# A change to a kernel

A Trainium2 kernel in raw Bass for eight cores. Each change is traced through the code before it is run; then its result is given, and at the end why.

## The inputs

From the reference program:

~~~python
kernel_name = 'mk_pixart_seq_d2_seqx_r4_1ea5ff'
~~~

The reference program's inputs, by name, type and shape, before any split over the cores:

~~~text
x: float32 [4, 512, 256]
cond_1024: float32 [4, 256]
ctx_768: float32 [4, 64, 192]
L0_xcond_n1_w: float32 [256, 512]
L0_xcond_n1_b: float32 [512]
L0_xcond_n2_w: float32 [256, 512]
L0_xcond_n2_b: float32 [512]
L0_xcond_n3_w: float32 [256, 512]
L0_xcond_n3_b: float32 [512]
L0_xcond_q1: float32 [256, 1024]
L0_xcond_k1: float32 [256, 1024]
L0_xcond_v1: float32 [256, 1024]
L0_xcond_o1_w: float32 [1024, 256]
L0_xcond_o1_b: float32 [256]
L0_xcond_q2: float32 [256, 1024]
L0_xcond_k2: float32 [192, 1024]
L0_xcond_v2: float32 [192, 1024]
L0_xcond_o2_w: float32 [1024, 256]
L0_xcond_o2_b: float32 [256]
L0_xcond_ff_w1: float32 [256, 2048]
L0_xcond_ff_b1: float32 [2048]
L0_xcond_ff_w2: float32 [1024, 256]
L0_xcond_ff_b2: float32 [256]
L1_xcond_ln1_w: float32 [256]
L1_xcond_ln1_b: float32 [256]
L1_xcond_g1_w: float32 [256, 256]
L1_xcond_g1_b: float32 [256]
L1_xcond_b1_w: float32 [256, 256]
L1_xcond_b1_b: float32 [256]
L1_xcond_ln2_w: float32 [256]
L1_xcond_ln2_b: float32 [256]
L1_xcond_g2_w: float32 [256, 256]
L1_xcond_g2_b: float32 [256]
L1_xcond_b2_w: float32 [256, 256]
L1_xcond_b2_b: float32 [256]
L1_xcond_sa_wq: float32 [256, 1024]
L1_xcond_sa_wkv: float32 [256, 2048]
L1_xcond_sa_wo: float32 [1024, 256]
L1_xcond_sa_bo: float32 [256]
L1_xcond_ca_lnc_w: float32 [192]
L1_xcond_ca_lnc_b: float32 [192]
L1_xcond_ca_wq: float32 [256, 1024]
L1_xcond_ca_wkv: float32 [192, 2048]
L1_xcond_ca_wo: float32 [1024, 256]
L1_xcond_ca_bo: float32 [256]
L1_xcond_ff_w1: float32 [256, 1024]
L1_xcond_ff_b1: float32 [1024]
L1_xcond_ff_w2: float32 [1024, 256]
L1_xcond_ff_b2: float32 [256]
~~~

## The kernel

This version passes the check below. Parts that the changes do not touch are left out, as marked.

~~~python
import concourse.bass as bass
import numpy as np
from concourse import mybir
from contextlib import ExitStack
F32 = mybir.dt.float32
F32R = mybir.dt.float32r
ALU = mybir.AluOpType
ACT = mybir.ActivationFunctionType
AX = mybir.AxisListType
CORES = 8
B, N, D = 4, 512, 256
H, DH = 16, 64
J, DC = 64, 192
P = 128
PER_BATCH = CORES // B
OWN = N // PER_BATCH
HALF = N // 2
HT = HALF // P
TT = N // P
JT = N // P
KT = D // P
HP = H // 2
CP = DC // 2
FT = 4 * D // P
EPS = 1e-5
SCALE = DH ** -0.5
CHUNK = 1024
# ... lines 28 to 37 left out
TURN_BANKS = [4, 5]
CROSS_TURN_BANKS = [2, 3]
O_BANK, PROJ_BANK = 6, 7
FF_BANKS = [0, 1, 7, 6]
CTX1_BANKS = [2, 3]
V0_BANKS = [6, 4, 5, 6, 7, 6, 7, 6]
V1_BANKS = [0, 1, 2, 3] * 2
def out_bank(k, t):
    if k % 3 == 0:
        return PROJ_BANK if k == 3 and t == 0 else t
    return (CROSS_TURN_BANKS if k == 1 and t >= HT else LN_BANKS)[t % HT]
# ... lines 49 to 54 stand in the diff
    if k == 4 and g >= 2:
        return LN_BANKS[g - 2]
    return O_BANK if g == 1 else PROJ_BANK
def self_o_bank(k, g):
    return PROJ_BANK if k == 0 and g == 2 * HP - 2 else O_BANK
def cross_o_bank(k, g):
    return PROJ_BANK if (g % 2 if k == 4 else g == HP - 2) else O_BANK
class Signals:
    pass
class Chunk:
    pass
def build(nc, a, out):
# ... lines 67 to 71 left out
    def sem(name):
        return ctx.enter_context(nc.semaphore(name))
# ... lines 74 to 87 left out
    h_t = sb("h_t", [P, KT, HALF])
    h = parts("h", [P, KT, N])
    inner = parts("inner", [P, HP, N])
    probs = sb("probs", [P, 4, N])
    neg_max, sums, recips = (sb(n, [P, 32]) for n in ("neg_max", "sums", "recips"))
    stage = [sb(f"stage{i}", [P, CHUNK]) for i in range(SLOTS)]
    probs_t_or_rot = sb("probs_t_or_rot", [P, 2 * JT * N])
    v_or_q = sb("v_or_q", [P, JT * D * 4])
# ... lines 96 to 100 left out
    bank = [ctx.enter_context(nc.psum_tensor(f"bank{i}", [P, 512], F32)) for i in range(8)]
    def q_parts(par, nq):
        return [t[:, (2 * CHUNK + par * N):(2 * CHUNK + par * N) + nq] for t in qk_or_ff]
    def k_parts(par):
        return [t[:, (3 * CHUNK + par * N):(3 * CHUNK + par * N) + N] for t in qk_or_ff]
    def probs_t(nq):
        return probs_t_or_rot[:, 0:2 * JT * nq].rearrange("p (h j i) -> p h j i", h=2, j=JT)
# ... lines 108 to 111 left out
    v_all = v_or_q[:, :].rearrange("p (t c) -> p t c", t=JT)
    q_t = v_or_q[:, 0:HP * HALF].rearrange("p (s i) -> p s i", s=HP)
    q_sin_t = v_or_q[:, HP * HALF:2 * HP * HALF].rearrange("p (s i) -> p s i", s=HP)
# ... lines 115 to 125 left out
        sem(n) for n in ("ctx_steps", "ctx_std", "ctx_turned", "ctx_ready"))
    stats_done, aggr_done, rstd_steps, normed = (
        sem(n) for n in ("stats_done", "aggr_done", "rstd_steps", "normed"))
    turned, h_act, h_dve = sem("turned"), sem("h_act"), sem("h_dve")
    biased, out_done, x_updated = sem("biased"), sem("out_done"), sem("x_updated")
    sig = []
    for k, name in enumerate(SUBLAYERS):
        s = Signals()
        if k % 3 == 0:
            s.q_proj = sem(f"{name}_q_proj")
            s.k_proj = sem(f"{name}_k_proj")
            s.v_proj = sem(f"{name}_v_proj")
            s.v = sem(f"{name}_v")
            s.q_high = sem(f"{name}_q_high")
            s.k_high = sem(f"{name}_k_high")
            s.q = sem(f"{name}_q")
            s.k = sem(f"{name}_k")
            s.scores = sem(f"{name}_scores")
            s.neg_max = sem(f"{name}_neg_max")
            s.exp = sem(f"{name}_exp")
# ... lines 146 to 152 stand in the diff
            if k == 3:
                s.q_cos = sem(f"{name}_q_cos")
                s.k_cos = sem(f"{name}_k_cos")
                s.q_sin = sem(f"{name}_q_sin")
                s.k_sin = sem(f"{name}_k_sin")
                s.q_sum = sem(f"{name}_q_sum")
                s.k_sum = sem(f"{name}_k_sum")
        elif k % 3 == 1:
            s.ctx_k_proj = sem(f"{name}_ctx_k_proj")
# ... lines 162 to 164 left out
            s.q_proj = sem(f"{name}_q_proj")
# ... lines 166 to 169 left out
            s.exp = sem(f"{name}_exp")
            s.sums = sem(f"{name}_sums")
            s.recip = sem(f"{name}_recip")
            s.probs = {e: sem(f"{name}_probs_by_{e}") for e in ("dve", "pool")}
            s.probs_turned = sem(f"{name}_probs_turned")
            s.probs_t = sem(f"{name}_probs_t")
            s.o = sem(f"{name}_o")
            s.o_high = sem(f"{name}_o_high")
            s.inner = sem(f"{name}_inner")
            if k == 4:
                s.ctx_rot = sem(f"{name}_ctx_rot")
                s.k_swapped = sem(f"{name}_k_swapped")
        else:
            s.up = sem(f"{name}_up")
            s.gelu = sem(f"{name}_gelu")
            s.high = sem(f"{name}_high")
            s.inner = sem(f"{name}_inner")
# ... lines 187 to 192 stand in the diff
        return probs[:, 2 * (g % 2) if k == 1 else g, :]
    def cross_shifted(k, g):
        return probs[:, 2 * (g % 2) + 1 if k == 1 else g, :]
    def cross_normalise(engine, e, k, g):
        z, p = sig[k], cross_probs(k, g).rearrange("p (r j) -> p r j", j=J)
        of_unit = recips[:, 8 * (g % 4):8 * (g % 4) + 8].unsqueeze(2).to_broadcast([P, 8, J])
        engine.wait_ge(z.recip, g + 1)
        engine.tensor_tensor(p, p, of_unit, ALU.mult).then_inc(z.probs[e], 1)
    def norm_of(k, half):
# ... lines 202 to 205 left out
    def add_chunk(name, src, dst=None, at=0, free=None, rounds="pool", rests="pool", read=None):
        c = Chunk()
        c.name, c.src, c.index, c.slot = name, src, len(order), len(order) % SLOTS
        c.arrived = (staged[c.slot], 16 * (c.index // SLOTS + 1))
        c.width = src.shape[1]
        c.raw = stage[c.slot][0:src.shape[0], 0:c.width]
        c.split, c.free, c.rounds, c.rests = dst is not None, free, rounds, rests
        if c.split:
            c.high, c.low = (t[:, at * CHUNK:at * CHUNK + c.width] for t in dst)
            c.high_done = (rounded[rounds], 1 + sum(o.split and o.rounds == rounds for o in order))
            c.done = (split[rests], 1 + sum(o.split and o.rests == rests for o in order))
        else:
            c.done = read
# ... lines 219 to 239 left out
    for part in range(2):
        at = slice(part * CHUNK // 2, (part + 1) * CHUNK // 2)
# ... lines 242 to 247 left out
    add_qk(0, 2, (sig[0].q_proj, 2))
# ... lines 249 to 253 left out
    add_qk(0, 3, (sig[0].q_proj, 4))
# ... lines 255 to 258 left out
    add_ff0(0, (sig[0].q_proj, 6))
    add_ff0(1, (sig[0].q_proj, 8))
# ... lines 261 to 263 left out
    add_v(1, 0, (sig[1].q_proj, 6), rounds="act")
# ... lines 265 to 268 left out
    add_v(1, 1, (sig[1].q_proj, 8))
    add_qk(1, 0, (sig[2].up, FT + 2))
    add_qk(1, 1, (sig[2].up, FT + 4))
    add_qk(1, 2, (sig[3].k_proj, 2), rounds="act")
    add_qk(1, 3, (sig[3].k_proj, 4), rounds="act")
# ... lines 274 to 283 left out
    def tokens(half):
        return slice(half * HALF, half * HALF + HALF)
# ... lines 286 to 292 left out
    def full(t):
        return t[tuple(slice(None) for _ in t.shape)]
    @block.sync
    def _(sp):
        def load_x(half):
            sp.dma_start(x[:, half * HT:half * HT + HT, :],
                         a["x"][tokens(half), :].rearrange("(t p) d -> p t d", p=P))\
                .then_inc(x_arrived[half], 16)
        load_x(0)
        for c in order:
# ... lines 303 to 305 left out
            if c.index >= SLOTS:
                sp.wait_ge(*order[c.index - SLOTS].done)
            sp.dma_start(c.raw, c.src).then_inc(staged[c.slot], 16)
# ... lines 309 to 315 left out
    def _(pool):
        def pieces(width):
            return [slice(at, at + min(PIECE, width)) for at in range(0, width, PIECE)]
        def do_split(*names):
            for name in names:
# ... lines 321 to 332 left out
                ins.then_inc(c.done[0], 1)
# ... lines 334 to 358 left out
        def rotate_k(s):
            z = sig[3]
            pool.wait_ge(z.k_cos, 2 * (s + 1))
# ... lines 362 to 368 left out
        def rotate_q(s):
            z = sig[3]
            pool.wait_ge(z.q_cos, 2 * (s + 1))
            pool.tensor_tensor(rot_q[:, 1, :], rot_q[:, 1, :], rope_sin[:, 0:OWN], ALU.mult)\
# ... lines 373 to 408 left out
        for g in range(units):
            cross_normalise(pool, "pool", 1, g)
            do_split(*{0: ["out1_0"], 1: ["out1_1"], 2: ["ff0_2"], 3: ["ff0_3"], 4: ["v1_0"]}.get(g, []))
# ... lines 412 to 424 left out
        rest_at = {0: ["qk1_2"], 2: ["qk1_3"], 3: ["out3_0"], 4: ["out3_1"], 5: ["xq1_0"], 6: ["xq1_1"]}
        for s in range(HP):
# ... lines 427 to 429 left out
            do_split(*rest_at.get(s, []))
# ... lines 431 to 440 left out
    def _(pe):
        mm = pe.matmul
        PRODUCTS = ((0, 0), (1, 0), (0, 1))
        def mm_parts(to, weights, acts, low_done, acts_turned=False, begins=True, ends=True):
            steps = [(kt, w, y) for w, y in PRODUCTS for kt in range(len(weights))]
            for n, (kt, w, y) in enumerate(steps):
                if n == 2 * len(weights):
                    pe.wait_ge(*low_done)
                lhs, rhs = weights[kt][w], acts[kt][y]
                if acts_turned:
                    lhs, rhs = rhs, lhs
                ins = mm(to, lhs, rhs, start=(begins and n == 0),
                         stop=(ends and n == len(steps) - 1))
            return ins
        def keep_warm(n, to=IDLE_BANK):
            for i in range(n):
                pe.transpose(bank[to][:, 0:P], ident[:, :], ident[:, :])
# ... lines 458 to 470 left out
        def out_part(k, t, inners, low_done, **flags):
            at = slice(t * P, t * P + P)
            w = [p[:, :].rearrange("p (t c) -> p t c", t=HP) for p in out_w]
            return mm_parts(bank[out_bank(k, t)][:, 0:D], [[y[:, kt, :] for y in w] for kt in inners],
                            [[y[:, kt, at] for y in inner] for kt in inners], low_done, True, **flags)
        def out_begin(k, t, n, low_done):
            for c in range(2):
                pe.wait_ge(*chunks[f"out{k}_{c}"].done)
            out_part(k, t, range(n), low_done, ends=False)
        def out_end(k, t, n, low_done):
            out_part(k, t, range(n, HP), low_done, begins=False).then_inc(out_done, 1)
        def project(k, s, n, to, at_tokens, done=None):
            part = "ab"[s] if k == 0 and s < 2 else ""
            pe.wait_ge(*chunks[f"qk{k // 3}_{s // 2}{part}"].done)
            at = (s // 2 % 2) * CHUNK + (s % 2) * (CHUNK // 2) + n * KT * P
            ins = mm_parts(bank[to][:, at_tokens],
                           [[w[:, at + kt * P:at + kt * P + P] for w in qk_or_ff] for kt in range(KT)],
                           [[y[:, kt, at_tokens] for y in h] for kt in range(KT)],
                           h_low(norm_of(k, (at_tokens.stop - 1) // HALF)))
            if done:
                ins.then_inc(done, 1)
        def project_v(k, u, to):
            c, t = V_UNITS[k][u]
            pe.wait_ge(*chunks[f"v{k // 3}_{c}"].done)
            w = [p[:, c * CHUNK:c * CHUNK + CHUNK].rearrange("p (t c) -> p t c", t=KT)
                 for p in v_or_xq_w]
            mm_parts(bank[to][:, :], [[y[:, kt, :] for y in w] for kt in range(KT)],
                     [[y[:, kt, t * P:t * P + P] for y in h] for kt in range(KT)],
                     h_low(norm_of(k, t // HT)), True).then_inc(sig[k].v_proj, 1)
        def self_attention(k):
            z, nq, per = sig[k], QUERIES[k], QUERIES[k] // HALF
            def score(s, a, i):
                g = (s * per + a) * 4
                if g:
                    pe.wait_ge(z.exp, g - 4 + i + 2)
                it = 2 * a + i // 2
                for j, (lo, hi) in enumerate(((0, 0), (0, 1), (1, 0))):
# ... lines 508 to 510 left out
                        pe.wait_ge(z.k, s + 1)
                    for head in range(2):
                        r = slice(DH * head, DH * head + DH)
                        ins = mm(bank[SCORE_BANKS[i + head]][:, :],
                                 q_parts(s % 2, nq)[hi][r, it * P:it * P + P],
                                 k_parts(s % 2)[lo][r, :], start=(j == 0), stop=(j == 2))
                        if j == 2:
                            ins.then_inc(z.scores, 1)
            def turn(g, i):
# ... lines 520 to 534 stand in the diff
                        ins = mm(bank[self_o_bank(k, g)][DH * head:DH * head + DH, at],
                                 v_all[:, jt, c:c + DH], probs_t(nq)[:, head, jt, at],
                                 start=(jt == 0), stop=(jt == JT - 1))
                ins.then_inc(z.o, 1)
            def next_qk(s, n):
                if k == 0 and n == 1:
                    if s == 2:
                        pe.wait_ge(z.v, 2 * TT)
                    elif s > 2:
                        beside_read(s - 2)
                    project(k, s, 1, PROJ_BANK, slice(0, nq), z.k_proj)
                elif k == 0:
# ... lines 547 to 559 stand in the diff
                    if k == 3 and s == HP - 1:
                        pe.wait_ge(z.k_cos, 2 * HP)
                        inner_ready(k, 2)
                        out_begin(k, 0, 2, (z.inner, 2))
                    if a == 0:
                        pe.wait_ge(z.q_high, s + 1)
                        pe.wait_ge(z.k_high, s + 1)
                    if k == 3 and s == 0:
                        pe.wait_ge(z.v, 2 * TT - 2)
                    score(s, a, 0)
                    if k == 0 and g >= 2:
                        pe.wait_ge(*((z.v, 2 * TT) if g == 2 else (z.inner, g - 2)))
                        weigh(g - 2)
                    if k == 3 and s == HP - 1:
                        pe.wait_ge(z.inner, s - 2)
# ... lines 575 to 584 left out
                    score(s, a, 2)
                    if g:
                        turn(g - 1, 2)
                        turn(g - 1, 3)
                    if k == 0 and g == 0:
                        pe.wait_ge(z.k, 1)
                        project_v(k, 0, V0_BANKS[0])
                    if k == 0 and a == 0 and s + 1 < HP:
                        next_qk(s + 1, 0)
# ... lines 594 to 600 stand in the diff
                    if k == 0 and s == 0:
                        for u in range(max(4 * a, 1), 4 * a + 4):
                            if u >= 3:
                                pe.wait_ge(*((z.q, 2) if u == 4 else (z.v, 1 if u == 3 else u - 1)))
                            project_v(k, u, V0_BANKS[u])
                    elif k == 0 and a == 1:
                        pe.wait_ge(z.q, min(s + 2, HP))
                        beside(s)
            g = HP * per - 1
            if k == 0:
                def begin(t):
                    n = (HP - 1) * per + t // HT - 1
                    inner_ready(k, n)
                    out_begin(k, t, HP - 1, (z.inner, n))
                def end(t):
                    n = g + t // HT
                    inner_ready(k, n)
                    out_end(k, t, HP - 1, (z.inner, n))
                pe.wait_ge(z.exp, 4 * g + 2)
# ... lines 620 to 628 left out
                pe.wait_ge(z.exp, 4 * g + 4)
                begin(HT)
                pe.wait_ge(z.inner, g - 1)
# ... lines 632 to 636 left out
            else:
                n = HP - 2
                inner_ready(k, n)
                out_part(k, 0, range(2, n), (z.inner, n), begins=False, ends=False)
                pe.wait_ge(z.inner, g - 1)
# ... lines 642 to 644 left out
                pe.wait_ge(z.exp, 4 * g + 2)
                out_begin(k, 1, 2, (z.inner, n))
                turn(g, 2)
                turn(g, 3)
                out_part(k, 1, range(2, 4), (z.inner, n), begins=False, ends=False)
                pe.wait_ge(z.inner, g)
                weigh(g)
                out_part(k, 1, range(4, n), (z.inner, n), begins=False, ends=False)
                inner_ready(k, HP)
                for t in range(HT):
                    out_end(k, t, n, (z.inner, HP))
        def beside(s):
            if s == 6:
                pe.wait_ge(ctx_steps, 3)
                for c in range(2):
                    ins = pe.transpose(bank[PROJ_BANK][0:CP, P + c * J:P + c * J + J],
                                       ctx_norm[:, c * CP:c * CP + CP], ident[0:J, 0:J])
                ins.then_inc(ctx_turned, 1)
            if s in (2, 3):
                ctx_keys(0, s - 2, PROJ_BANK)
            if s in (4, 5):
                ctx_values(0, s - 4, PROJ_BANK)
# ... lines 667 to 674 left out
        def ctx_keys(layer, c, to):
# ... lines 676 to 678 left out
            for i in range(HP // 2):
                for kt in range(2):
                    ins = mm(bank[to][:, i * J:i * J + J], w[:, kt, i * P:i * P + P],
                             ctx_t[:, layer, kt, :], start=(kt == 0), stop=(kt == 1))
            ins.then_inc(sig[3 * layer + 1].ctx_k_proj, 1)
        def ctx_values(layer, c, to):
# ... lines 685 to 687 left out
            for kt in range(2):
                for head in range(2):
                    to_rows = bank[to][J * head:J * head + J, 0:HP // 2 * DH]
# ... lines 691 to 693 left out
        def front_q(k, g):
            p = 2 * (g % (HP // 2))
            half = g // (HP // 2)
            pe.wait_ge(*chunks[f"xq{k // 3}_{p // 4}"].done)
            to = cross_q_bank(k, g)
            for i in range(2):
                at = (p + i) * KT * P
                ins = mm_parts(bank[to][:, i * HALF:i * HALF + HALF],
                               [[w[:, at + kt * P:at + kt * P + P] for w in v_or_xq_w]
                                for kt in range(KT)],
                               [[y[:, kt, tokens(half)] for y in h] for kt in range(KT)],
                               h_low(norm_of(k, half)))
            ins.then_inc(sig[k].q_proj, 1)
        def cross_score(k, g):
# ... lines 708 to 713 left out
            for i in range(2):
                for it in range(HT):
                    at = (i * HT + it) * P
                    ins = mm(bank[g % 2][:, at:at + P], q_t[:, p + i, it * P:it * P + P],
                             k_diag[:, p + i, :], start=True, stop=(k == 1))
                    if k == 4:
                        ins = mm(bank[g % 2][:, at:at + P], q_sin_t[:, p + i, it * P:it * P + P],
                                 k_swapped[:, p + i, :], start=False, stop=True)
            ins.then_inc(z.scores, 1)
        def cross_turn(k, g):
            z = sig[k]
            pe.wait_ge(*cross_probs_done(k, g))
            if g >= 2:
                pe.wait_ge(z.probs_t, g - 1)
            elif k == 1:
# ... lines 729 to 732 left out
            ins.then_inc(z.probs_turned, 1)
        def cross_weigh(k, g):
            z, p = sig[k], 2 * (g % (HP // 2))
            pe.wait_ge(z.probs_t, g + 1)
            if k == 4 and g >= 2:
                pe.wait_ge(z.inner, g - 1)
            if k == 1 and g:
                pe.wait_ge(*((z.q, HP) if g == HP - 2 else (z.inner, min(g, HP - 2))))
            for i in range(2):
                ins = mm(bank[cross_o_bank(k, g)][:, i * HALF:i * HALF + HALF], v_diag[:, p + i, :],
                         cross_probs_t[:, g % 2, i * HALF:i * HALF + HALF], start=True, stop=True)
# ... lines 744 to 747 left out
        def up(k, n):
# ... lines 749 to 753 left out
            per = CHUNK // (each * KT * P)
            pe.wait_ge(*chunks[f"ff{k // 3}_{m // per}"].done)
            for i in range(each):
                at = (m * each + i) * KT * P
                ins = mm_parts(bank[FF_BANKS[n % 4]][:, i * HALF:i * HALF + HALF],
                               [[w[:, at + kt * P:at + kt * P + P] for w in qk_or_ff]
                                for kt in range(KT)],
                               [[y[:, kt, tokens(half)] for y in h] for kt in range(KT)],
                               h_low(norm_of(k, half)))
            ins.then_inc(z.up, 1)
        def inner_ready(k, n):
            pe.wait_ge(sig[k].high if k % 3 == 2 else sig[k].o_high, n)
        def out_tile(k, t, n):
            tiles_left, steps_left = (2, 1) if k % 3 == 1 else (3, 3)
            first = HP - tiles_left
            inner_ready(k, n - steps_left)
            out_begin(k, t, first, (sig[k].inner, n - steps_left))
            inner_ready(k, n)
            out_end(k, t, first, (sig[k].inner, n))
# ... lines 773 to 779 left out
        for half in range(2):
            h_ready(half)
            project(0, 0, 0, PROJ_BANK, tokens(half), half and sig[0].q_proj)
            project(0, 0, 1, O_BANK, tokens(half), half and sig[0].k_proj)
# ... lines 784 to 816 left out
        pe.wait_ge(sig[1].inner, units)
# ... lines 818 to 829 left out
                pe.wait_ge(x_updated, outs_before(1, 1) + c + 1)
                ctx_keys(1, c, CTX1_BANKS[c])
            if n in (11, 13):
                c = n // 2 - 5
                pe.wait_ge(sig[4].ctx_k, 2 * (c + 1))
                ctx_values(1, c, CTX1_BANKS[c])
        h_ready(6)
        for u in range(2 * TT):
            if u == 4:
                norm_turn(7)
                pe.wait_ge(sig[2].gated, 2 * FT)
                project(3, 0, 0, O_BANK, tokens(0), sig[3].q_proj)
                project(3, 0, 1, PROJ_BANK, tokens(0))
                h_ready(7)
                project(3, 0, 1, PROJ_BANK, tokens(1), sig[3].k_proj)
            if u == 6:
                pe.wait_ge(sig[3].q_cos, 2)
                project(3, 1, 0, O_BANK, tokens(0), sig[3].q_proj)
            if u == 7:
                pe.wait_ge(sig[3].k_cos, 2)
                project(3, 1, 1, PROJ_BANK, slice(0, N), sig[3].k_proj)
            if u >= 4:
                pe.wait_ge(sig[3].v, u - 3)
            elif u < 2:
                pe.wait_ge(sig[2].gated, 2 * FT - 3 + u)
            else:
                pe.wait_ge(sig[4].ctx_v, u - 1)
            project_v(3, u, V1_BANKS[u])
            if u == 0:
# ... lines 859 to 874 left out
        for t in range(HT):
            out_begin(4, t, 2, (sig[4].inner, 1))
# ... lines 877 to 882 left out
        for t in range(HT):
            out_part(4, t, range(2, 6), (sig[4].inner, units - 1), begins=False, ends=False)
            inner_ready(4, units)
            out_end(4, t, 6, (sig[4].inner, units))
# ... lines 887 to 894 left out
    def _(act):
        act.dma_start(ident[:, :], a["ident"]).then_inc(ident_in, 16)
        act.dma_start(cond_and_vec[:, :], a["cond_and_vec"]).then_inc(vectors_in, 16)
        def do_round(*names):
            for name in names:
                c = chunks[name]
                act.wait_ge(*c.arrived)
                if c.free:
                    act.wait_ge(*c.free)
                act.activation(c.high, c.raw, ACT.Copy).then_inc(c.high_done[0], 1)
        def sum_ada_0():
            for by, c in (("dve", 0), ("dve", 1), ("pool", 2), ("pool", 3)):
                weights = ada_by_channel(0)[:, c, :]
                act.wait_ge(ada_0_scaled[by], c % 2 + 1)
                act.activation(weights, weights, ACT.Copy, accum_out=ada_sums[:, 0, c:c + 1])\
                    .then_inc(ada_0_done, 1)
        def h_out(m):
# ... lines 912 to 916 left out
            act.activation(h_t[:, 0, :], bank[ln_bank(m, 0)][:, 0:HALF], ACT.Identity,
                           bias=coef[:, LN_OF[k], 1, 0:1], scale=coef[:, LN_OF[k], 0, 0:1])\
                .then_inc(h_act, 1)
            act.wait_ge(h_act, 2 * m + 1)
            act.activation(h[0][:, 0, tokens(half)], h_t[:, 0, :], ACT.Copy).then_inc(h_act, 1)
        def q_high(k, s, bank_of):
            z, nq = sig[k], QUERIES[k]
            if k == 3:
                act.wait_ge(z.q_sum, s + 1)
                src = rot_q[:, 0, :]
            else:
                act.wait_ge(z.q_proj, s + 1)
                src = bank[bank_of][:, 0:nq]
            act.activation(q_parts(s % 2, nq)[0], src, ACT.Copy, scale=SCALE).then_inc(z.q_high, 1)
        def k_high(k, s, bank_of):
            z = sig[k]
            if k == 3:
                act.wait_ge(z.k_sum, s + 1)
                src = rot_k[:, 0, :]
            else:
                act.wait_ge(z.k_proj, s + 1)
                src = bank[bank_of][:, :]
            act.activation(k_parts(s % 2)[0], src, ACT.Copy).then_inc(z.k_high, 1)
        def v_out(k, u, to):
            c, t = V_UNITS[k][u]
            act.wait_ge(sig[k].v_proj, u + 1)
            act.activation(v_all[:, t, c * 512:c * 512 + 512], bank[to][:, :], ACT.Copy)\
                .then_inc(sig[k].v, 1)
        def ctx_v_out(k, c, to):
# ... lines 946 to 949 left out
            p = slice(c * HP // 2, (c + 1) * HP // 2)
            for head in range(2):
                r = slice(J * head, J * head + J)
                ins = act.activation(v_diag[r, p, DH * head:DH * head + DH],
                                     bank[to][r, 0:HP // 2 * DH].rearrange("p (s d) -> p s d", d=DH),
                                     ACT.Copy)
            ins.then_inc(z.ctx_v, 1)
        def self_attention(k):
            z, nq, per = sig[k], QUERIES[k], QUERIES[k] // HALF
# ... lines 959 to 964 stand in the diff
            def turned_out(g, i):
                it = 2 * (g % per) + i // 2
# ... lines 967 to 979 stand in the diff
                        o_high(g - 2)
                    if g:
                        turned_out(g - 1, 0)
                        turned_out(g - 1, 1)
                    exp(g, 0)
# ... lines 985 to 1013 stand in the diff
            act.wait_ge(z.q_proj, g + 1)
            act.activation(q_t[:, p:p + 2, :].rearrange("p s i -> p (s i)"),
                           bank[cross_q_bank(1, g)][:, :], ACT.Copy).then_inc(z.q, 1)
        def cross_turned_out(k, g):
            z = sig[k]
            act.wait_ge(z.probs_turned, g + 1)
            act.activation(cross_probs_t[:, g % 2, :], bank[CROSS_TURN_BANKS[g % 2]][:, :],
                           ACT.Copy).then_inc(z.probs_t, 1)
        def cross_exp(k, g):
            z = sig[k]
            act.wait_ge(z.shifted, g + 1)
            act.activation(cross_probs(k, g), cross_shifted(k, g), ACT.Exp, scale=SCALE).then_inc(z.exp, 1)
        def cross_o_high(k, g):
            z, p = sig[k], 2 * (g % (HP // 2))
            act.wait_ge(z.o, g + 1)
            act.activation(inner[0][:, p:p + 2, tokens(g // (HP // 2))],
                           bank[cross_o_bank(k, g)][:, :].rearrange("p (s i) -> p s i", s=2), ACT.Copy)\
                .then_inc(z.o_high, 1)
        def gelu(k, n):
            z, m = sig[k], n % FT
            act.wait_ge(z.up, n + 1)
            src = bank[FF_BANKS[n % 4]]
            if k == 2:
                if n >= 2:
                    act.wait_ge(z.gated, n - 1)
                dst, src, bias = probs[:, n % 2, 0:HALF], src[:, HALF:2 * HALF], FT + m
            else:
                if n >= 4:
                    act.wait_ge(z.inner, n - 3)
                dst, src, bias = probs[:, n % 4, 0:HALF], src[:, 0:HALF], 2 * FT + m
            act.activation(dst, src, ACT.Gelu, bias=ff_bias[:, bias:bias + 1], scale=1.0)\
                .then_inc(z.gelu, 1)
        def ff_high(k, n):
            z, m, half = sig[k], n % FT, n // FT
            if k == 2:
                act.wait_ge(z.gated, n + 1)
                src = probs[:, 2 + n % 2, 0:HALF]
            else:
                act.wait_ge(z.gelu, n + 1)
                src = probs[:, n % 4, 0:HALF]
            act.activation(inner[0][:, m, tokens(half)], src, ACT.Copy).then_inc(z.high, 1)
        sum_ada_0()
        do_round("qk0_0a")
        h_out(0)
        h_out(1)
        do_round("qk0_0b")
        q_high(0, 0, PROJ_BANK)
        k_high(0, 0, O_BANK)
# ... lines 1062 to 1067 left out
        for g in range(units):
# ... lines 1069 to 1077 left out
            do_round(*{0: ["out1_0"], 1: ["out1_1"], 2: ["ff0_2"], 3: ["ff0_3"], 4: ["v1_0"]}.get(g, []))
# ... lines 1079 to 1085 left out
        for n in range(2 * FT):
# ... lines 1087 to 1089 left out
            if n in (2, 4):
                do_round(f"out2_{n // 2 - 1}")
# ... lines 1092 to 1098 left out
        for u in range(2 * TT):
            if u == 4:
                h_out(7)
            if u == 7:
                k_high(3, 0, None)
            v_out(3, u, V1_BANKS[u])
            if u == 5:
                q_high(3, 0, None)
        q_high(3, 1, None)
        self_attention(3)
        do_round("out4_0", "out4_1")
        h_out(8)
        units = HP // 2
        do_round("ff1_0", "ff1_1")
# ... lines 1113 to 1124 left out
        do_round("out5_0", "out5_1")
# ... lines 1126 to 1132 left out
    def _(dve):
        def rest(name):
            c = chunks[name]
            dve.wait_ge(*c.high_done)
            dve.tensor_tensor(c.low, c.raw, c.high, ALU.subtract).then_inc(c.done[0], 1)
# ... lines 1138 to 1157 left out
        def h_out(m):
            k, half = NORMS[m]
            at = tokens(half)
# ... lines 1161 to 1164 left out
            dve.tensor_scalar(h_t[:, 1, :], bank[ln_bank(m, 1)][:, 0:HALF],
# ... lines 1166 to 1180 left out
        def ada_out(e):
            at = 4 * e if e < 3 else 12 + 8 * (e - 3)
            src = ada_sums[:, e, :]
            if e:
                dve.wait_ge(ada_scaled, e)
                dve.tensor_reduce(src, ada_by_channel(e), AX.X, ALU.add).then_inc(ada_done, 1)
# ... lines 1187 to 1189 left out
            scale, shift = coef[:, e, 0, :], coef[:, e, 1, :]
            if e >= 3:
                scale, shift = ada_tmp[:, 0, :], ada_tmp[:, 1, :]
            done = coef_ready if e < 3 else coef_steps
            dve.scalar_tensor_tensor(out=scale, in0=src[:, 0:2], scalar=1.0,
                                     in1=ada_vec[:, at:at + 2], op0=ALU.add, op1=ALU.add)\
                .then_inc(done, 1)
            dve.tensor_tensor(shift, src[:, 2:4], ada_vec[:, at + 2:at + 4], ALU.add)\
                .then_inc(done, 1)
# ... lines 1199 to 1217 left out
        def ctx_turned_out(to):
            dve.wait_ge(ctx_turned, 1)
            for c in range(2):
                dve.tensor_scalar(ctx_t[:, 1, c, :], bank[to][0:CP, P + c * J:P + c * J + J],
                                  ctx_vec[:, 0, c:c + 1], ctx_vec[:, 1, c:c + 1], ALU.mult, ALU.add)\
                    .then_inc(ctx_ready, 1)
        def ctx_k_out(k, c, to):
            z, p = sig[k], slice(c * HP // 2, (c + 1) * HP // 2)
            n = HP // 2
            src = bank[to][:, 0:n * J].rearrange("p (s j) -> p s j", j=J)
            dve.wait_ge(z.ctx_k_proj, c + 1)
            if k == 4:
# ... lines 1230 to 1233 left out
                dve.tensor_tensor(by_pair[0], src, cos, ALU.mult).then_inc(z.ctx_rot, 1)
                dve.stream_shuffle(rot_ctx[:, 1, :], bank[to][:, 0:n * J], SWAP).then_inc(z.ctx_rot, 1)
# ... lines 1236 to 1238 left out
            elif c == 0:
                dve.wait_ge(pool_setup, 5)
            for head in range(2):
                r, at = slice(DH * head, DH * head + DH), slice(J * head, J * head + J)
# ... lines 1243 to 1245 left out
                else:
                    dve.tensor_copy(k_diag[r, p, at], src[r, :, :]).then_inc(z.ctx_k, 1)
# ... lines 1248 to 1258 left out
        def q_low(k, s, bank_of):
            z, nq = sig[k], QUERIES[k]
            high, low = q_parts(s % 2, nq)
            src = rot_q[:, 0, :] if k == 3 else bank[bank_of][:, 0:nq]
            dve.wait_ge(z.q_high, s + 1)
            dve.scalar_tensor_tensor(out=low, in0=src, scalar=SCALE, in1=high, op0=ALU.mult,
                                     op1=ALU.subtract).then_inc(z.q, 1)
        def k_low(k, s, bank_of):
            z = sig[k]
            high, low = k_parts(s % 2)
            src = rot_k[:, 0, :] if k == 3 else bank[bank_of][:, :]
            dve.wait_ge(z.k_high, s + 1)
            dve.tensor_tensor(low, src, high, ALU.subtract).then_inc(z.k, 1)
        def k_cos(s):
            z = sig[3]
            dve.wait_ge(z.k_proj, s + 1)
            if s:
                dve.wait_ge(z.k, s)
            dve.tensor_tensor(rot_k[:, 0, :], bank[PROJ_BANK][:, :], rope_cos[:, :], ALU.mult)\
                .then_inc(z.k_cos, 1)
            dve.stream_shuffle(rot_k[:, 1, :], bank[PROJ_BANK][:, :], SWAP).then_inc(z.k_cos, 1)
        def q_cos(s):
            z = sig[3]
# ... lines 1282 to 1288 stand in the diff
            z, per = sig[k], QUERIES[k] // HALF
            at = tokens(g % per)
            dve.wait_ge(z.o_high, g + 1)
            dve.tensor_tensor(inner[1][:, g // per, at], bank[self_o_bank(k, g)][:, at],
                              inner[0][:, g // per, at], ALU.subtract).then_inc(z.inner, 1)
        def self_attention(k):
            z, nq, per = sig[k], QUERIES[k], QUERIES[k] // HALF
            def row_max(g, i):
                n = 4 * g + i
                dve.wait_ge(z.scores, n + 1)
                dve.tensor_reduce(neg_max[:, n % 8:n % 8 + 1], bank[SCORE_BANKS[i]][:, :], AX.X,
                                  ALU.max, negate=True).then_inc(z.neg_max, 1)
            def recip(g, pair):
                n = 4 * g + 2 * pair
# ... lines 1303 to 1342 stand in the diff
                            ctx_k_out(1, s - 2, PROJ_BANK)
                        if s in (1, 2, 3, 4):
                            ada_out(s)
                        if s == 5:
# ... lines 1347 to 1355 stand in the diff
            return t[:, 8 * (g % 4):8 * (g % 4) + 8]
        def across(ap):
            return ap.unsqueeze(2).to_broadcast([P, 8, J])
        def cross_max(k, g):
            z = sig[k]
            dve.wait_ge(z.scores, g + 1)
            dve.tensor_reduce(of_unit(neg_max, g), by_row(bank[g % 2][:, :]), AX.X, ALU.max, negate=True)\
                .then_inc(z.neg_max, 1)
# ... lines 1364 to 1368 left out
        def cross_sum(k, g):
            z = sig[k]
            dve.wait_ge(z.exp, g + 1)
            dve.tensor_reduce(of_unit(sums, g), by_row(cross_probs(k, g)), AX.X, ALU.add)\
                .then_inc(z.sums, 1)
        def cross_recip(k, g):
            z = sig[k]
            dve.wait_ge(z.sums, g + 1)
            dve.reciprocal(of_unit(recips, g), of_unit(sums, g)).then_inc(z.recip, 1)
        def cross_o_low(k, g):
            z, p = sig[k], 2 * (g % (HP // 2))
            at = tokens(g // (HP // 2))
            dve.wait_ge(z.o_high, g + 1)
            dve.tensor_tensor(inner[1][:, p:p + 2, at],
                              bank[cross_o_bank(k, g)][:, :].rearrange("p (s i) -> p s i", s=2),
                              inner[0][:, p:p + 2, at], ALU.subtract).then_inc(z.inner, 1)
        def cross_q_out(g):
            z, p = sig[4], 2 * g
            src = bank[cross_q_bank(4, g)][:, :].rearrange("p (s i) -> p s i", s=2)
            cos, sin = (t[:, 0:OWN].unsqueeze(1).to_broadcast([P, 2, OWN]) for t in (rope_cos, rope_sin))
            dve.wait_ge(z.q_proj, g + 1)
            dve.tensor_tensor(q_t[:, p:p + 2, :], src, cos, ALU.mult).then_inc(z.q, 1)
            dve.scalar_tensor_tensor(out=q_sin_t[:, p:p + 2, :], in0=src, scalar=-1.0, in1=sin,
                                     op0=ALU.mult, op1=ALU.mult).then_inc(z.q, 1)
        def gate(n):
            z, m = sig[2], n % FT
            dve.wait_ge(z.gelu, n + 1)
            if n >= 2:
                dve.wait_ge(z.inner, n - 1)
            dve.scalar_tensor_tensor(out=probs[:, 2 + n % 2, 0:HALF],
                                     in0=bank[FF_BANKS[n % 4]][:, 0:HALF],
                                     scalar=ff_bias[:, m:m + 1], in1=probs[:, n % 2, 0:HALF],
                                     op0=ALU.add, op1=ALU.mult).then_inc(z.gated, 1)
        def ff_low(k, n):
            z, m, at = sig[k], n % FT, tokens(n // FT)
            src = probs[:, 2 + n % 2, 0:HALF] if k == 2 else probs[:, n % 4, 0:HALF]
            dve.wait_ge(z.high, n + 1)
            dve.tensor_tensor(inner[1][:, m, at], src, inner[0][:, m, at], ALU.subtract)\
                .then_inc(z.inner, 1)
# ... lines 1408 to 1418 left out
        q_low(0, 0, PROJ_BANK)
        k_low(0, 0, O_BANK)
# ... lines 1421 to 1423 left out
        o_low(0, 2 * HP - 1)
# ... lines 1425 to 1472 left out
        q_cos(0)
        k_cos(0)
        q_low(3, 0, None)
        q_cos(1)
        k_low(3, 0, None)
        k_cos(1)
        q_low(3, 1, None)
# ... lines 1480 to 1509 left out
QUERIES = {0: N, 3: OWN}
# ... lines 1511 to 1513 left out
def kernel(**inputs):
# ... lines 1515 to 1567 left out
    for core in range(CORES):
        b, part = divmod(core, PER_BATCH)
        first = np.roll(np.arange(N), -part * OWN)
        per_core = {
            "x": g["x"][b][first],
# ... lines 1573 to 1575 left out
            "rope_cos": cos[:, first], "rope_sin": sin[:, first],
# ... lines 1577 to 1581 left out
    out = nc.dram_tensor("out_dram", (OWN, D), F32, kind="ExternalOutput").ap()
# ... lines 1583 to 1586 left out
~~~

## The check

Each version is built for the chip and then run in the instruction-level simulator with its race detector on. The run must end, and the outputs must be finite and agree with the reference within bounds. A version can fail by a data race, a semaphore race, a deadlock, NaN or inf, wrong values, a read of memory that it has not written, or a refusal by the build. The simulator fills memory that was never written with NaN and refuses most reads of bytes that still belong to an earlier tile.

## Change 1, to the kernel above

~~~diff
--- before.py
+++ after.py
@@ -49,6 +49,7 @@
 def ln_bank(m, kt):
     return (0, 1)[kt] if m == 1 else LN_BANKS[kt]
 NORMALISES = {1: ["pool"] * HP, 4: ["pool", "pool", "pool", "dve"]}
+TURNED_BY = {0: ["act"] * 4, 3: ["dve", "dve", "dve", "act"]}
 def number(engines, g):
     return engines[:g + 1].count(engines[g])
 def cross_q_bank(k, g):
@@ -146,7 +147,7 @@
             s.recip = sem(f"{name}_recip")
             s.probs = sem(f"{name}_probs")
             s.probs_turned = sem(f"{name}_probs_turned")
-            s.probs_t = sem(f"{name}_probs_t")
+            s.probs_t = {e: sem(f"{name}_probs_t_by_{e}") for e in sorted(set(TURNED_BY[k]))}
             s.o = sem(f"{name}_o")
             s.o_high = sem(f"{name}_o_high")
             s.inner = sem(f"{name}_inner")
@@ -187,6 +188,9 @@
             if k == 2:
                 s.gated = sem(f"{name}_gated")
         sig.append(s)
+    def turned_done(k, g, i):
+        e = TURNED_BY[k][i]
+        return sig[k].probs_t[e], TURNED_BY[k].count(e) * g + number(TURNED_BY[k], i)
     def cross_probs_done(k, g):
         return sig[k].probs[NORMALISES[k][g]], number(NORMALISES[k], g)
     def cross_probs(k, g):
@@ -520,15 +524,18 @@
                 pe.wait_ge(z.probs, 4 * g + i + 1)
                 if k == 0 and g == 0:
                     pe.wait_ge(z.v, 3)
-                if 4 * g + i > 1:
-                    pe.wait_ge(z.probs_t, 4 * g + i - 1)
+                if i > 1:
+                    pe.wait_ge(*turned_done(k, g, i - 2))
+                elif g:
+                    pe.wait_ge(*turned_done(k, g - 1, i + 2))
                 for jt in range(JT):
                     ins = pe.transpose(bank[TURN_BANKS[i % 2]][:, jt * P:jt * P + P],
                                        probs[:, i, jt * P:jt * P + P], ident[:, :])
                 ins.then_inc(z.probs_turned, 1)
             def weigh(g):
                 at = tokens(g % per)
-                pe.wait_ge(z.probs_t, 4 * (g + 1))
+                pe.wait_ge(*turned_done(k, g, 2))
+                pe.wait_ge(*turned_done(k, g, 3))
                 for jt in range(JT):
                     for head in range(2):
                         c = g // per * P + DH * head
@@ -547,13 +554,11 @@
                     pe.wait_ge(z.k, s + 1)
                     project(k, s, 0, PROJ_BANK, slice(0, nq), z.q_proj)
                 elif n == 1:
-                    pe.wait_ge(z.k_cos, 2 * s)
+                    pe.wait_ge(z.q_cos, 2 * (s + 1))
                     project(k, s, 1, PROJ_BANK, slice(0, N), z.k_proj)
                 else:
-                    pe.wait_ge(z.q_cos, 2 * s)
-                    if s >= 4:
-                        pe.wait_ge(z.inner, s - 3)
-                    project(k, s, 0, O_BANK, slice(0, nq), z.q_proj)
+                    pe.wait_ge(z.k_cos, 2 * s)
+                    project(k, s, 0, PROJ_BANK, slice(0, nq), z.q_proj)
             for s in range(HP):
                 for a in range(per):
                     g = s * per + a
@@ -594,7 +599,6 @@
                     if k == 3 and s + 2 < HP:
                         next_qk(s + 2, 1)
                     if k == 3 and 0 < s < HP - 2:
-                        pe.wait_ge(z.q_cos, 2 * min(s + 3, HP))
                         if s > 1:
                             pe.wait_ge(z.inner, s - 1)
                         weigh(s - 1)
@@ -959,6 +963,8 @@
             def exp(g, i):
                 n = 4 * g + i
                 act.wait_ge(z.neg_max, n + 1)
+                if k == 3 and g:
+                    act.wait_ge(z.probs_turned, n - 3)
                 act.activation(probs[:, i, :], bank[SCORE_BANKS[i]][:, :], ACT.Exp,
                                bias=neg_max[:, n % 8:n % 8 + 1], scale=1.0,
                                accum_out=sums[:, n % 8:n % 8 + 1]).then_inc(z.exp, 1)
@@ -967,13 +973,37 @@
                 act.wait_ge(z.probs_turned, 4 * g + i + 1)
                 act.activation(probs_t(nq)[:, i % 2, :, it * P:it * P + P],
                                bank[TURN_BANKS[i % 2]][:, :].rearrange("p (j i) -> p j i", j=JT),
-                               ACT.Copy).then_inc(z.probs_t, 1)
+                               ACT.Copy).then_inc(z.probs_t["act"], 1)
+            def normalise(g, i):
+                n = 4 * g + i
+                act.wait_ge(z.recip, n // 2 + 1)
+                act.activation(probs[:, i, :], probs[:, i, :], ACT.Copy,
+                               scale=recips[:, n % 8:n % 8 + 1]).then_inc(z.probs, 1)
             def o_high(g):
                 at = tokens(g % per)
                 act.wait_ge(z.o, g + 1)
                 act.activation(inner[0][:, g // per, at], bank[self_o_bank(k, g)][:, at], ACT.Copy)\
                     .then_inc(z.o_high, 1)
-            for s in range(HP):
+            for s in range(HP if k == 3 else 0):
+                exp(s, 0)
+                exp(s, 1)
+                if s >= 2:
+                    o_high(s - 2)
+                if s + 1 < HP:
+                    k_high(k, s + 1, None)
+                if s:
+                    turned_out(s - 1, 3)
+                exp(s, 2)
+                exp(s, 3)
+                normalise(s, 0)
+                if s + 2 < HP:
+                    q_high(k, s + 2, None)
+                normalise(s, 1)
+                do_round(*{0: ["qk1_2"], 2: ["qk1_3"], 3: ["out3_0"], 4: ["out3_1"],
+                           5: ["xq1_0"], 6: ["xq1_1"]}.get(s, []))
+                normalise(s, 2)
+                normalise(s, 3)
+            for s in range(HP if k == 0 else 0):
                 for a in range(per):
                     g = s * per + a
                     if g >= 2:
@@ -985,29 +1015,25 @@
                     exp(g, 1)
                     if a == 0 and s + 1 < HP:
                         k_high(k, s + 1, PROJ_BANK)
-                    if k == 0 and g == 0:
+                    if g == 0:
                         v_out(k, 0, V0_BANKS[0])
                     if g:
                         turned_out(g - 1, 2)
                         turned_out(g - 1, 3)
                     exp(g, 2)
                     exp(g, 3)
-                    if k == 0 and a == 0 and s + 1 < HP:
+                    if a == 0 and s + 1 < HP:
                         q_high(k, s + 1, PROJ_BANK)
-                    if k == 3 and s + 2 < HP:
-                        q_high(k, s + 2, None)
-                    if k == 0 and s == 0:
+                    if s == 0:
                         for u in range(max(4 * a, 1), 4 * a + 4):
                             v_out(k, u, V0_BANKS[u])
-                    if k == 0 and a == 1 and s in (4, 5):
+                    if a == 1 and s in (4, 5):
                         ctx_v_out(1, s - 4, PROJ_BANK)
-                    if k == 3:
-                        do_round(*{0: ["qk1_2"], 2: ["qk1_3"], 3: ["out3_0"], 4: ["out3_1"],
-                                   5: ["xq1_0"], 6: ["xq1_1"]}.get(s, []))
             g = HP * per - 1
             o_high(g - 1)
             for i in range(4):
-                turned_out(g, i)
+                if TURNED_BY[k][i] == "act":
+                    turned_out(g, i)
             o_high(g)
         def cross_q_out(g):
             z, p = sig[1], 2 * (g % (HP // 2))
@@ -1282,7 +1308,7 @@
             dve.wait_ge(z.q_proj, s + 1)
             if s:
                 dve.wait_ge(z.q, s)
-            src = bank[O_BANK][:, 0:OWN]
+            src = bank[O_BANK if s < 2 else PROJ_BANK][:, 0:OWN]
             dve.tensor_tensor(rot_q[:, 0, :], src, rope_cos[:, 0:OWN], ALU.mult).then_inc(z.q_cos, 1)
             dve.stream_shuffle(rot_q[:, 1, :], src, SWAP).then_inc(z.q_cos, 1)
         def o_low(k, g):
@@ -1303,40 +1329,60 @@
                 dve.wait_ge(z.exp, n + 2)
                 dve.reciprocal(recips[:, n % 8:n % 8 + 2], sums[:, n % 8:n % 8 + 2])\
                     .then_inc(z.recip, 1)
+            def turned_out(g, i):
+                it = 2 * (g % per) + i // 2
+                dve.wait_ge(z.probs_turned, 4 * g + i + 1)
+                dve.tensor_copy(probs_t(nq)[:, i % 2, :, it * P:it * P + P],
+                                bank[TURN_BANKS[i % 2]][:, :].rearrange("p (j i) -> p j i", j=JT))\
+                    .then_inc(z.probs_t["dve"], 1)
             def normalise(g, i):
                 n = 4 * g + i
                 dve.wait_ge(z.recip, n // 2 + 1)
                 dve.tensor_scalar(probs[:, i, :], probs[:, i, :], recips[:, n % 8:n % 8 + 1], None,
                                   ALU.mult).then_inc(z.probs, 1)
-            for s in range(HP):
+            for s in range(HP if k == 3 else 0):
+                row_max(s, 0)
+                if s:
+                    turned_out(s - 1, 0)
+                row_max(s, 1)
+                if s:
+                    turned_out(s - 1, 1)
+                if s + 2 < HP:
+                    q_cos(s + 2)
+                row_max(s, 2)
+                recip(s, 0)
+                if s >= 2:
+                    o_low(k, s - 2)
+                if s:
+                    turned_out(s - 1, 2)
+                if s + 1 < HP:
+                    k_low(k, s + 1, None)
+                row_max(s, 3)
+                if s + 2 < HP:
+                    k_cos(s + 2)
+                recip(s, 1)
+                if s + 2 < HP:
+                    q_low(k, s + 2, None)
+            for s in range(HP if k == 0 else 0):
                 for a in range(per):
                     g = s * per + a
-                    if k == 3 and 2 <= s < HP - 1:
-                        o_low(k, s - 2)
                     row_max(g, 0)
                     row_max(g, 1)
-                    if g >= 2 and (k == 0 or s == HP - 1):
+                    if g >= 2:
                         o_low(k, g - 2)
-                    if k == 3 and s + 2 < HP:
-                        q_cos(s + 2)
-                    if k == 0 and a == 0 and s + 1 < HP:
+                    if a == 0 and s + 1 < HP:
                         k_low(k, s + 1, PROJ_BANK)
                     row_max(g, 2)
-                    if k == 3 and s + 1 < HP:
-                        k_low(k, s + 1, None)
                     row_max(g, 3)
                     recip(g, 0)
                     normalise(g, 0)
                     normalise(g, 1)
-                    if k == 0 and a == 0 and s + 1 < HP:
+                    if a == 0 and s + 1 < HP:
                         q_low(k, s + 1, PROJ_BANK)
-                    if k == 3 and s + 2 < HP:
-                        k_cos(s + 2)
-                        q_low(k, s + 2, None)
                     recip(g, 1)
                     normalise(g, 2)
                     normalise(g, 3)
-                    if k == 0 and a == 1:
+                    if a == 1:
                         if s == 0:
                             ctx_stats_out()
                         if s in (2, 3):
@@ -1347,9 +1393,13 @@
                             ctx_norm_out()
                         if s == 6:
                             ctx_turned_out(PROJ_BANK)
-            o_low(k, g - 1)
             if k == 3:
-                o_low(k, g)
+                turned_out(HP * per - 1, 0)
+                turned_out(HP * per - 1, 1)
+            o_low(k, HP * per - 1 - 1)
+            if k == 3:
+                turned_out(HP * per - 1, 2)
+                o_low(k, HP * per - 1)
         def by_row(ap):
             return ap.rearrange("p (r j) -> p r j", j=J)
         def of_unit(t, g):
~~~

### Trace

1. Hunks in order.
 - `TURNED_BY`: k=0 all "act"; k=3 is dve, dve, dve, act.
 - `s.probs_t` becomes a dict of semaphores, one per engine.
 - `turned_done` gives (semaphore, count).
 - `turn`/`weigh` waits are rewritten over TURN_BANKS 4, 5.
 - `next_qk` for k=3: both projections go to PROJ_BANK (7), waits swapped, `inner` wait dropped.
 - The `q_cos` wait before `weigh(s - 1)` is removed.
 - ACT `exp` gains a `probs_turned` wait. ACT gains `normalise` and its own k=3 loop; the k=0 loop loses its k=3 branches.
 - The ACT tail turns out only "act" pieces.
 - `q_cos` reads bank 6 for s<2, else 7.
 - DVE gains `turned_out`, a k=3 loop and a new tail.

2. Counts, k=0. `turned_done(0,g,i)` = 4g+i+1. For i>1 the wait is 4g+i-1; for i<2 it is 4(g-1)+i+3 = 4g+i-1. Both equal the removed wait. `weigh` waits 4g+3 and 4g+4. Equivalent.

3. Counts, k=3. "dve" values are 3g+1, 3g+2, 3g+3; "act" is g+1. `turn(g,0)` waits dve 3g (piece 2 of g-1, bank 4). `turn(g,1)` waits act g (piece 3 of g-1, bank 5). `turn(g,2)` waits dve 3g+1; `turn(g,3)` waits dve 3g+2. Every overwrite of bank 4 or 5 follows its last reader. `weigh(g)` waits dve 3g+3, covering pieces 0 to 2, and act g+1. Each semaphore has one incrementing engine, so no other increment can meet a wait.

4. Can `turned_out(g,0)` overwrite `probs_t` while `weigh(g-1)` still reads it? It waits for `turn(g,0)`. On PE, `weigh(s-1)` in trip s precedes `turn(s,0)` in trip s+1, and the Trainium skill on TensorE states that matmuls start and complete in program order. That settles g=1 to 5. The late `weigh(5)` and `weigh(6)` stand in left-out lines near `pe.wait_ge(z.inner, s - 2)` and `pe.wait_ge(z.inner, g - 1)`; not guessed.

5. PROJ_BANK sharing. q of s=2 (PE trip 0) waits `k_cos` 4, so k of s=1 has been read from bank 7. k of s=2 waits `q_cos` 6, so both readers of q 2 are done. Middle: q of 5 waits `k_cos` 10, k of 5 waits `q_cos` 12. Last: k of 7 waits `q_cos` 16, and `out_begin(k, 0, 2, …)` into bank 7 follows `k_cos` 16. Writes and reads alternate under waits.

6. O_BANK without the removed waits. Its last q contents are s=1, read by `q_cos(1)`. `weigh(0)` runs in PE trip 1, after `next_qk(2,1)` waited `q_cos` 6. Later, `weigh(s-1)` waits `inner` s-1, hence `o_low(s-2)`. The bank now holds only attention output, so the old q waits have nothing left to protect.

7. `probs`: does `exp(g,i)` overwrite before PE has turned it? n-3 = 4(g-1)+i+1, exactly `turn(g-1,i)`. That turn waited for `z.probs`, so the same-engine write by `normalise(g-1,i)` is ordered too.

8. ACT `normalise` reads `probs` that ACT itself wrote. `recip` n//2+1 is incremented after `dve.wait_ge(z.exp, n + 2)`: pieces 0, 1 need exp 4s+2 and pieces 2, 3 need 4s+4. The same-engine read goes through a semaphore. `recips` columns repeat after two units: `recip(s,0)` waits `exp(s,1)`, which waited for `turn(s-1,1)`, which on PE follows `turn(s-2,3)`, which waited for `normalise(s-2,3)`. Ordered. `sums` and `neg_max` keep their chain through `row_max`, which DVE issues after the older `recip`.

9. Operand rules. ACT Copy with a `[P,1]` `scale`: the Trainium skill on ScalarE allows scale as an immediate or a per-partition pointer. DVE `tensor_copy` has one PSUM input, shape [128,4,128] on both sides, fp32 to SBUF. Legal on those statements.

10. Deadlock, trip 0. DVE: row_max 0, 1, then `q_cos(2)` needs q_proj 3. PE issues it with only `k_cos` 4 outstanding, from the prologue; the call itself is in the left-out lines, and printed lines after `score(s, a, 2)` hold only the n=1 call. DVE then does row_max 2, recip, `k_low(1)` after ACT `k_high(1)`, row_max 3, `k_cos(2)`. ACT: exp 0, 1, `k_high(1)`, exp 2, 3, `normalise(0,0)` on recip 1, `q_high(2)`. DVE's `recip(0,1)` precedes its `q_low(2)`, which waits only for that `q_high`. Moves on.

11. Trip 3. PE `turn(2,0)`, `turn(2,1)` need probs 9, 10, dve 6 and act 2, all from trip 2. DVE turns them out, then `q_cos(5)`. ACT exp 0, 1 need probs_turned 9, 10; `o_high(1)` needs `weigh(1)` of PE trip 2; `k_high(4)` needs `k_cos(4)` of trip 2. `turned_out(2,3)` needs `turn(2,3)`, which needs dve 8, already given. DVE `o_low(1)`, `turned_out(2,2)`, `k_low(4)`, row_max 3, `k_cos(5)` are served by those. PE's `weigh(2)` waits `inner` 2, which is that `o_low(1)`. No cycle. The Pool order of `rotate_q`/`rotate_k` is left out; `q_low(5)` comes after both cos steps, so either order works.

12. q and k buffers. `q_high(s+2)` overwrites the parity that `score(s)` reads, after `exp(s,3)`, hence after all scores of s. `k_high(s+1)` and `k_low(s+1)` overwrite the buffer of s-1, after its scores. `rot_k` is refilled only after `wait_ge(z.k, s)`, and `rot_q` only after `z.q`. Ordered.

13. Last trips. In trip 7, PE waits `inner` 5, from `o_low(4)` in DVE trip 6. After the loop, DVE turns out (7,0), (7,1), runs `o_low(6)`, turns out (7,2), runs `o_low(7)`. ACT runs `o_high(6)`, turns out (7,3), runs `o_high(7)`. PE `turn(7,2)` needs dve 22, `turn(7,3)` dve 23, `weigh(7)` `inner` 7, dve 24 and act 8. Given `weigh(6)` before these, all are reachable. For k=0, `o_low(k, 14)` is kept and `o_low(0, 2 * HP - 1)` follows as before.

14. Weighing. No fault was found in the printed lines. The riskiest new access is ACT overwriting `probs` in `exp` while PE may still transpose it; `act.wait_ge(z.probs_turned, n - 3)` closes it. The riskiest moved write, q into bank 7, is closed by `pe.wait_ge(z.k_cos, 2 * s)`. What remains open is the placement of left-out lines. The forecast is that the version passes.

Verdict before the run: it passes the check (chance of passing: 87 in 100).

### Result

The version passed the check. It also gave the right result on a Trainium2 chip.

## Why change 1 passed

A near version failed with a data race:

~~~text
PsumBankConflict: PSUM bank conflict (core 0): Activation READ(bank6) and the earlier PE WRITE(bank6) both use PSUM bank 6, partitions 0-31, and nothing orders them: the earlier instruction is PE instruction #1649 and engine Activation is only synchronized with PE instructions through #1643.
Prior Instruction I-2964 :  PE Matmult out=[dt.float32@bank6_set+256:[[512, 128], [1, 256]]] in=[dt.float32r@h_low_set+512:[[1024, 128], [1, 256]], dt.float32r@qk_or_ff_high_set+128:[[4096, 128], [1, 128]]] start_tensor_calc=False stop_tensor_calc=True tile_size=(128, 128) tile_position=(0, 0)  update:S[self1_q_proj]++1
[cut]
~~~

From that version to this one (the hunks that bear on the fault; 3 others are left out):

~~~diff
--- before.py
+++ after.py
@@ -484,9 +484,9 @@
         def out_end(k, t, n, low_done):
             out_part(k, t, range(n, HP), low_done, begins=False).then_inc(out_done, 1)
-        def project(k, s, n, to, at_tokens, done=None, first=0):
+        def project(k, s, n, to, at_tokens, done=None):
             part = "ab"[s] if k == 0 and s < 2 else ""
             pe.wait_ge(*chunks[f"qk{k // 3}_{s // 2}{part}"].done)
             at = (s // 2 % 2) * CHUNK + (s % 2) * (CHUNK // 2) + n * KT * P
-            ins = mm_parts(bank[to][:, first + at_tokens.start:first + at_tokens.stop],
+            ins = mm_parts(bank[to][:, at_tokens],
                            [[w[:, at + kt * P:at + kt * P + P] for w in qk_or_ff] for kt in range(KT)],
                            [[y[:, kt, at_tokens] for y in h] for kt in range(KT)],
@@ -555,9 +555,9 @@
                     project(k, s, 0, PROJ_BANK, slice(0, nq), z.q_proj)
                 elif n == 1:
-                    pe.wait_ge(z.k_cos, 2 * s)
+                    pe.wait_ge(z.q_cos, 2 * (s + 1))
                     project(k, s, 1, PROJ_BANK, slice(0, N), z.k_proj)
                 else:
-                    pe.wait_ge(z.q_cos, 2 * s)
-                    project(k, s, 0, O_BANK, slice(0, nq), z.q_proj, HALF)
+                    pe.wait_ge(z.k_cos, 2 * s)
+                    project(k, s, 0, PROJ_BANK, slice(0, nq), z.q_proj)
             for s in range(HP):
                 for a in range(per):
@@ -1310,5 +1309,5 @@
             if s:
                 dve.wait_ge(z.q, s)
-            src = bank[O_BANK][:, HALF:HALF + OWN]
+            src = bank[O_BANK if s < 2 else PROJ_BANK][:, 0:OWN]
             dve.tensor_tensor(rot_q[:, 0, :], src, rope_cos[:, 0:OWN], ALU.mult).then_inc(z.q_cos, 1)
             dve.stream_shuffle(rot_q[:, 1, :], src, SWAP).then_inc(z.q_cos, 1)
~~~

It could most easily have broken at bank 6. The change drops `pe.wait_ge(z.inner, s - 3)` from the q projection. For s = 4 that wait meant inner 1, hence `o_low(0)`, which itself waits for `o_high(0)`.

The passing version no longer needs it: `project(k, s, 0, PROJ_BANK, slice(0, nq), z.q_proj)` moves q to bank 7, and `q_cos` reads `O_BANK if s < 2 else PROJ_BANK`. Bank 7 alternates under `k_cos` 2s and `q_cos` 2(s + 1). In the loop bank 6 takes only attention output.

The near version dropped the same wait but kept q in bank 6, from column `HALF`. Its message names a PE write at +256 with weight offset +128, which fits s = 0 or 4 with n = 0, kt = 1. It is s = 4, issued in trip 2: the passing version also keeps the s = 0 projection in bank 6, so that one is not at fault. The reader is `o_high(0)`, since `o_high(1)` waits for `weigh(1)`, which PE issues after that projection. The gap from #1643 to #1649 is six, the length of one q projection.

The deciding rule, in the message and on the PSUM page, is that two engines on one bank and quadrant must be ordered, even at disjoint columns.

The trace in hindsight. The forecast was right. Steps 5 and 6 decided it: step 5 recounts the bank 7 handover (4, 6; 10, 12; 16) correctly, and step 6 finds that bank 6 "now holds only attention output". Step 14 ranks the overwrite of `probs` as riskiest; the near run shows bank 6 was the closer call, which step 6 had closed. Steps 4, 10, 11 and 13 rested partly on left-out lines: the late `weigh(5)` and `weigh(6)`, the n = 0 call of `next_qk`, and the Pool order. The check's pass settles these for the simulator; on the chip the result was right.

To carry over. When a change drops a wait that kept a PSUM bank's next PE write behind another engine's read, check that the write and the read no longer share a bank and quadrant, or that another wait still orders them; other columns of the same bank are not enough.
